# A change to a kernel

A Trainium2 kernel in raw Bass. Each change is traced through the code before it is run; then its result is given, and at the end why.

## The inputs

The reference program's inputs, by name, type and shape:

~~~text
x: float32 [128, 128, 128]
adj: float32 [128, 128, 128]
L0_gnn_Wq: float32 [128, 128]
L0_gnn_bq: float32 [128]
L0_gnn_Wk: float32 [128, 128]
L0_gnn_bk: float32 [128]
L0_gnn_Wv: float32 [128, 128]
L0_gnn_bv: float32 [128]
L0_gnn_Wo: float32 [128, 128]
L0_gnn_bo: float32 [128]
L0_ffn_Wr: float32 [128, 8]
L0_ffn_W1s: float32 [128, 512]
L0_ffn_b1s: float32 [512]
L0_ffn_W2s: float32 [512, 128]
L0_ffn_b2s: float32 [128]
L0_ffn_W1p: float32 [8, 128, 512]
L0_ffn_b1p: float32 [8, 512]
L0_ffn_W2p: float32 [8, 512, 128]
L0_ffn_b2p: float32 [8, 128]
~~~

## The kernel

This version passes the check below. Parts that the changes do not touch are left out, as marked.

~~~python
from contextlib import ExitStack
import concourse.bass as bass
from concourse import mybir
ALU = mybir.AluOpType
ACT = mybir.ActivationFunctionType
AX_X = mybir.AxisListType.X
F32 = mybir.dt.float32
U32 = mybir.dt.uint32
I32 = mybir.dt.int32
F16 = mybir.dt.float16
BF16 = mybir.dt.bfloat16
P = 128
NT = 128
GT = 4
NG = NT // GT
H = 8
HD = 16
VW = HD + 1
NEG = -9000000000000000.0
EPS = 1e-5
E = 8
EA = E + 1
FC = 4
F = FC * P
TOP = 2
SHARED = E
UT = GT * P
NU = TOP * NT * P // UT + E
ROW = P + 2
XS = 64.0
WS = 64.0
HS = 16.0
PS = 1024.0
VS = 16.0
def attention_phase(nc, ctx, d, x_res, x_rows, logits, xT_dram, slots_dram):
    def sb(name, shape, dt=F32):
        return ctx.enter_context(nc.sbuf_tensor(name, shape, dt))
    def ps(name, shape, dt=F32):
        return ctx.enter_context(nc.psum_tensor(name, shape, dt))
    def sem(name):
        return ctx.enter_context(nc.semaphore(name))
# ... lines 42 to 61 left out
    QT = sb("QT", [P, 2, GT * P])
    KT = sb("KT", [P, 2, 2, GT * P])
    V = sb("V", [P, 2, 2, GT, H, VW], F16)
# ... lines 65 to 72 left out
    x16 = sb("x16", [P, GT, 2, P], F16)
# ... lines 74 to 87 left out
    S = ps("S", [P, 4, 512])
    PT = ps("PT", [P, 2, H, P], F16)
    PV = ps("PV", [P, 512])
# ... lines 91 to 97 left out
    loaded = [sem("loaded0"), sem("loaded1")]
# ... lines 99 to 103 left out
    def wait(eng, name, count):
        if not (isinstance(count, int) and count <= 0):
            eng.wait_ge(s[name], count)
    def set_up(eng, g):
        if not isinstance(g, int):
            eng.wait_ge(prep, 4)
    def has(g, off=0, n=NG):
        return not isinstance(g, int) or 0 <= g - off < n
# ... lines 112 to 128 left out
    NCONST = 12
    nc_block = ctx.enter_context(nc.Block())
    @nc_block.sync
    def _(sp):
        for dst, src in ((ident[:], d["ident"]), (parity[:], d["parity"]), (wq[:], d["Wq"]), (wk[:], d["Wk"]),
                         (wv[:], d["Wv"]), (wo[:], d["Wo"]), (wr[:], d["Wr"]),
                         (cols[:, 0:1], d["bq"].unsqueeze(1)), (cols[:, 1:2], d["bk"].unsqueeze(1)),
                         (cols[:, 2:3], d["bv"].unsqueeze(1)),
                         (bo_rows[:], d["bo"].unsqueeze(0).to_broadcast([P, P])),
                         (no_pair[:], d["no_pair"])):
            sp.dma_start(dst, src).then_inc(consts, 16)
        def load(g, q):
            wait(sp, "mask_ready", g - 1)
            sp.dma_start(x_res[:, bass.ds(g * GT, GT), :],
                         d["x"][bass.ds(g * GT, GT)].rearrange("b t c -> t b c")).then_inc(loaded[q], 16)
            sp.dma_start(adj[:, q], d["adj"][bass.ds(g * GT, GT)].rearrange("b t c -> t b c")).then_inc(loaded[q], 16)
        def store_xT(g, q):
            wait(sp, "x2T_sb", g + 1)
            sp.dma_start(xT_dram[bass.ds(g, 1)].rearrange("o p a t -> p o a t"),
                         xT[:, q].unsqueeze(1)).then_inc(xT_stored[q], 16)
        def blank_slots(unit, n):
            sp.dma_start(slots_dram[bass.ds(unit * UT, n * UT), :].rearrange("(j p) c -> p j c", p=P),
                         blank[:].unsqueeze(1).to_broadcast([P, n * GT, ROW])).then_inc(slots_blank, 16)
        load(0, 0)
        load(1, 1)
        load(2, 0)
        load(3, 1)
        loops = NG // 2 - 2
        per_loop = NU // loops
        sp.wait_ge(blank_ready, 2)
        blank_slots(loops * per_loop, NU - loops * per_loop)
        with sp.Fori(2, NG // 2) as r:
            load(2 * r, 0)
            load(2 * r + 1, 1)
            store_xT(2 * r - 4, 0)
            store_xT(2 * r - 3, 1)
            blank_slots((r - 2) * per_loop, per_loop)
        for g in range(NG - 4, NG):
            store_xT(g, g % 2)
        sp.wait_ge(slots_blank, 16 * (loops + 1))
        sp.wait_ge(xT_stored[0], 16 * NG // 2)
        sp.wait_ge(xT_stored[1], 16 * NG // 2)
    def pair_blocks(eng, step):
        step(-1, 1)
        step(0, 0)
        step(1, 1)
        with eng.Fori(1, NG // 2 - 1) as r:
            step(2 * r, 0)
            step(2 * r + 1, 1)
        step(NG - 2, 0)
        step(NG - 1, 1)
        step(NG, 0)
        step(NG + 1, 1)
    @nc_block.gpsimd
    def _(pool):
        pool.wait_ge(consts, 16 * NCONST)
        pool.memset(ones[:], 1.0).then_inc(prep, 1)
        pool.memset(V[:, :, 1, :, :, HD:VW], 0.0)
        pool.memset(V[:, :, 0, :, :, HD:VW], VS).then_inc(prep, 1)
        pool.memset(half[:], -0.5)
        pool.memset(blank[:, 0:P], 0)
        pool.memset(blank[:, P + 1:ROW], 0).then_inc(blank_ready, 1)
        pool.tensor_copy(blank[:, P:P + 1], no_pair[:]).then_inc(blank_ready, 1)
        pool.tensor_copy(ident16[:], ident[:]).then_inc(prep, 1)
        pool.tensor_copy(identb[:], ident[:]).then_inc(prep, 1)
        def norm1(g, q):
            wait(pool, "ln1_stats", g + 1)
            wait(pool, "xT_ps", g)
            pool.tensor_tensor(rs1[:, q], ve1[:, q], half[:], ALU.pow).then_inc(s["rs1_done"], 1)
            xg = x_res[:, bass.ds(g * GT, GT), :]
            pool.wait_ge(s["rs1_done"], 1)
            pool.tensor_tensor(xc[:], xg, mv1[:, q, :, 0:1].to_broadcast([P, GT, P]),
                               ALU.subtract).then_inc(s["xc1_done"], 1)
            wait(pool, "rs1_done", g + 1)
            wait(pool, "xc1_done", g + 1)
            pool.tensor_tensor(xn[:], xc[:], rs1[:, q].unsqueeze(2).to_broadcast([P, GT, P]),
                               ALU.mult).then_inc(s["xn_ready"], 1)
            set_up(pool, g)
            wait(pool, "xn_ready", g + 1)
            if isinstance(g, int) and g == 0:
                pool.wait_ge(prep, 11)
            pool.tensor_tensor(xg, xg, out_bias[:].unsqueeze(1).to_broadcast([P, GT, P]),
                               ALU.add).then_inc(s["bias_added"], 1)
        def split(g):
            wait(pool, "ln2_stats", g + 1)
            wait(pool, "rows_kept", g)
            pool.tensor_tensor(rs2s[:], ve2[:], half[:], ALU.pow).then_inc(s["rs2_done"], 1)
            pool.tensor_tensor(xc2[:], x_res[:, bass.ds(g * GT, GT), :], mv2[:, :, 0:1].to_broadcast([P, GT, P]),
                               ALU.subtract).then_inc(s["xc2_done"], 1)
            wait(pool, "rs2_done", g + 1)
            wait(pool, "xc2_done", g + 1)
            pool.tensor_tensor(xs2[:], xc2[:], rs2s[:].unsqueeze(2).to_broadcast([P, GT, P]),
                               ALU.mult).then_inc(s["xs2_done"], 1)
            set_up(pool, g)
            wait(pool, "x2T_ps", g)
            wait(pool, "xs2_done", g + 1)
            pool.tensor_copy(x16[:, :, 0], xs2[:]).then_inc(s["hi_done"], 1)
            wait(pool, "hi_done", g + 1)
            pool.tensor_tensor(x16[:, :, 1], xs2[:], x16[:, :, 0], ALU.subtract).then_inc(s["split_done"], 1)
            set_up(pool, g)
            wait(pool, "split_done", g + 1)
            pool.tensor_copy(x_rows[:, bass.ds(g * GT, GT), :], x16[:].rearrange("p j a c -> p j (a c)"))\
                .then_inc(s["rows_kept"], 1)
        def step(g, q):
            if isinstance(g, int) and g == -1:
                norm1(0, 0)
            if has(g, 2):
                split(g - 2)
            if has(g, -2):
                norm1(g + 2, q)
        pair_blocks(pool, step)
    @nc_block.vector
    def _(dve):
        dve.wait_ge(consts, 16 * NCONST)
        dve.wait_ge(prep, 4)
        dve.tensor_scalar(wr64[:], wr[:], WS, None, ALU.mult).then_inc(prep, 1)
        dve.tensor_scalar(bv_mat[:], ones[:], cols[:, 2:3], None, ALU.mult).then_inc(prep, 1)
        dve.tensor_scalar(qb[:], cols[:, 0:1], 0.25, None, ALU.mult).then_inc(prep, 1)
        dve.tensor_scalar(kb[:], parity[:], cols[:, 1:2], None, ALU.mult).then_inc(prep, 1)
        dve.wait_ge(prep, 8)
        dve.tensor_copy(wr16[:, 0], wr64[:]).then_inc(prep, 1)
        dve.wait_ge(prep, 9)
        dve.tensor_tensor(wr16[:, 1], wr64[:], wr16[:, 0], ALU.subtract).then_inc(prep, 1)
        dve.wait_ge(bias_ps, 1)
        dve.tensor_tensor(out_bias[:], M0[:, 0:P], bo_rows[:], ALU.add).then_inc(prep, 1)
        def stats1(g, q):
            set_up(dve, g)
            dve.wait_ge(loaded[q], (g // 2 + 1) * 32 if isinstance(g, int) else (g - q) * 16 + 32)
            wait(dve, "xn_ready", g - 1)
            wait(dve, "aggr1", g)
            for j in range(GT):
                last = dve.bn_stats(bn1[:, j, :], x_res[:, g * GT + j, :])
            last.then_inc(s["bn1_done"], 1)
            wait(dve, "bn1_done", g + 1)
            if not isinstance(g, int):
                dve.memset(turn[:], 0.0)
            for j in range(GT):
                last = dve.bn_aggr(mv1[:, q, j, :], bn1[:, j, :])
            last.then_inc(s["aggr1"], 1)
            wait(dve, "aggr1", g + 1)
            dve.tensor_scalar(ve1[:, q], mv1[:, q, :, 1], EPS, None, ALU.add).then_inc(s["ln1_stats"], 1)
        def mask(g, q):
            dve.wait_ge(loaded[q], (g // 2 + 1) * 32 if isinstance(g, int) else (g - q) * 16 + 32)
            wait(dve, "s_ps", (g - 1) * GT if isinstance(g, int) else g * GT - GT)
            dve.tensor_scalar(negmask[:, q], adj[:, q], 0.0, NEG, ALU.is_le, ALU.mult).then_inc(s["mask_ready"], 1)
        def residual_and_stats2(g):
            wait(dve, "out_ps", g + 1)
            wait(dve, "bias_added", g + 1)
            xg = x_res[:, bass.ds(g * GT, GT), :]
            dve.tensor_tensor(xg, M0[:, :].rearrange("p (j c) -> p j c", j=GT), xg, ALU.add).then_inc(s["x2_done"], 1)
            set_up(dve, g)
            wait(dve, "x2_done", g + 1)
# ... lines 281 to 290 left out
            wait(dve, "aggr2", g + 1)
            dve.tensor_scalar(ve2[:], mv2[:, :, 1], EPS, 1.0 / (XS * XS), ALU.add, ALU.mult).then_inc(s["ln2_stats"], 1)
        def normalise(t, j):
            wait(dve, "pv_ps", t + 1)
# ... lines 295 to 297 left out
            if j == 0:
                wait(dve, "aT_ps", t // GT if isinstance(t, int) else t * 0 + t_group(t))
            dve.tensor_tensor(attn[:, j], PVh[:, :, 0:HD], rden[:].unsqueeze(2).to_broadcast([P, H, HD]),
                              ALU.mult).then_inc(s["norm_done"], 1)
        group_now = [0]
        def t_group(t):
            return group_now[0]
# ... lines 305 to 313 left out
        def low_probs(t, b):
            wait(dve, "p_hi", t + 1)
            dve.scalar_tensor_tensor(out=p16[:, b, 1], in0=probs[:, b], scalar=PS, in1=p16[:, b, 0],
                                     op0=ALU.mult, op1=ALU.subtract).then_inc(s["p_lo"], 1)
        def keep_low_transposed(t):
            wait(dve, "pt_ps", t + 1)
            wait(dve, "pv_ps", t)
            dve.tensor_copy(pT16[:, 1], PT[:, 1]).then_inc(s["pt_lo_sb"], 1)
        def low_values(g, q):
            wait(dve, "v_hi", g + 1)
            dve.scalar_tensor_tensor(out=V[:, q, 1, :, :, 0:HD].rearrange("p j h c -> p (j h) c"),
                                     in0=M0[:, :].rearrange("p (j c) -> p j c", c=HD), scalar=VS,
                                     in1=V[:, q, 0, :, :, 0:HD].rearrange("p j h c -> p (j h) c"),
                                     op0=ALU.mult, op1=ALU.subtract).then_inc(s["v_sb"], 1)
        def step(g, q):
            if isinstance(g, int) and g == -1:
# ... lines 330 to 355 left out
    def _(act):
        act.wait_ge(prep, 8)
        def evac(task, g, q):
            if task == "xT":
                wait(act, "xT_ps", g + 1)
                act.activation(xnT[:], M0[:, :], ACT.Copy).then_inc(s["xT_sb"], 1)
            elif task == "Q":
                wait(act, "q_ps", g + 1)
                act.activation(QT[:, q], M0[:, :], ACT.Identity, bias=qb[:], scale=0.25).then_inc(s["q_sb"], 1)
            elif task == "K":
                wait(act, "k_ps", g + 1)
                act.activation(KT[:, q, 0], M0[:, :], ACT.Identity, bias=kb[:, 0:1], scale=parity[:, 0:1])
                act.activation(KT[:, q, 1], M0[:, :], ACT.Identity, bias=kb[:, 1:2],
                               scale=parity[:, 1:2]).then_inc(s["k_sb"], 1)
            elif task == "V":
                wait(act, "v_ps", g + 1)
                act.activation(V[:, q, 0, :, :, 0:HD].rearrange("p j h c -> p (j h) c"),
                               M0[:, :].rearrange("p (j c) -> p j c", c=HD), ACT.Copy, scale=VS).then_inc(s["v_hi"], 1)
            elif task == "aT":
                wait(act, "aT_ps", g + 1)
                act.activation(attnT[:], M0[:, :], ACT.Copy).then_inc(s["aT_sb"], 1)
            elif task == "x2T":
                wait(act, "x2T_ps", g + 1)
                if not isinstance(g, int) or g >= 2:
                    act.wait_ge(xT_stored[q], g * 8 if q == 0 else (g - 1) * 8)
                act.activation(xT[:, q], M16, ACT.Copy).then_inc(s["x2T_sb"], 1)
            elif task == "lg":
                set_up(act, g)
                wait(act, "lg_ps", g + 1)
                act.activation(logits[:, bass.ds(g * GT, GT), :], M0[:, 0:GT * E].rearrange("p (j e) -> p j e", e=E),
                               ACT.Copy, scale=1.0 / (XS * WS)).then_inc(s["lg_sb"], 1)
        def slot_tasks(g, q, j):
            a, b = {0: (("xT", g + 1, 1 - q), ("Q", g + 1, 1 - q)), 1: (("K", g + 1, 1 - q), ("V", g + 1, 1 - q)),
                    2: (("x2T", g - 2, q), ("aT", g - 1, 1 - q)), 3: (("lg", g - 2, q), None)}[j]
            return a, b
        def step(g, q):
            for j in range(GT):
                t = g * GT + j
                a = slot_tasks(g, q, j)[0]
                b = slot_tasks(g, q, j - 1)[1] if j else None
                if has(t, 1, NT):
                    wait(act, "sub_done", t)
                    pr = probs[:, (j - 1) % 2]
                    act.activation(pr, pr, ACT.Exp).then_inc(s["exp_done"], 1)
                    wait(act, "exp_done", t)
                    wait(act, "pt_ps", t - 2)
                    act.activation(p16[:, (j - 1) % 2, 0], pr, ACT.Copy, scale=PS).then_inc(s["p_hi"], 1)
                if b and has(b[1]):
                    evac(*b)
                if has(a[1]):
                    evac(*a)
                if has(t, 1, NT):
                    wait(act, "pt_ps", t)
                    wait(act, "pv_ps", t - 1)
                    act.activation(pT16[:, 0], PT[:, 0], ACT.Copy).then_inc(s["pt_hi_sb"], 1)
        pair_blocks(act, step)
    @nc_block.tensor
    def _(pe):
# ... lines 414 to 459 left out
        def step(g, q):
            for j in range(GT):
# ... lines 462 to 464 left out
                if has(t, 0, NT):
# ... lines 466 to 469 left out
                    for r in range(4):
                        rows = slice(32 * r, 32 * r + 32)
                        pe.matmul(S_heads[:, r], QT[rows, q, j * P:(j + 1) * P], KT[rows, q, :, j * P:(j + 1) * P],
                                  start=True, stop=False)
                    for r in range(4):
# ... lines 475 to 489 left out
                    m0_task(*tasks[0], g)
                if has(t, 1, NT):
                    wait(pe, "p_lo", t)
                    wait(pe, "pt_hi_sb", t - 1)
                    wait(pe, "pt_lo_sb", t - 1)
                    for part in range(2):
                        for h in range(H):
                            mm = pe.transpose(PT[:, part, h], p16[:, (j - 1) % 2, part, h], ident16[:])
                    mm.then_inc(s["pt_ps"], 1)
                if has(tasks[1][1]):
                    m0_task(*tasks[1], g)
        pair_blocks(pe, step)
def router_phase(nc, ctx, d, f, logits, mask, pair_weight, pair_slot, unit_expert):
    def sb(name, shape, dt=F32):
        return ctx.enter_context(nc.sbuf_tensor(name, shape, dt))
    def sem(name):
        return ctx.enter_context(nc.semaphore(name))
    rank_key = sb("rank_key", [P, E])
    before = sb("before", [P, P])
    all_ones = sb("all_ones", [P, P])
    unit_ids = sb("unit_ids", [1, NU])
    pick1 = sb("pick1", [P, NT, E])
    pick2 = sb("pick2", [P, NT, E])
    rest = sb("rest", [P, NT, E])
    eq = sb("eq", [P, NT, E])
    run_a = rest
    run_b = logits
    m1, m2, key, diff, e2, den, slot_f = (sb(f"rt_{n}", [P, NT]) for n in "abcdefg")
    need = sb("need", [P, E])
# ... lines 519 to 526 left out
    w_scaled, w_hi, w_split = sem("w_scaled"), sem("w_hi"), sem("w_split")
    loaded, diff_ready, exp2_ready = sem("rt_loaded"), sem("diff_ready"), sem("exp2_ready")
    routed, counts_ready, totals_ready = sem("routed"), sem("counts_ready"), sem("totals_ready")
    block = ctx.enter_context(nc.Block())
    w_src = [d["W1p"][e] for e in range(E)] + [d["W1s"]] + \
            [d["W2p"][e].rearrange("(c p) d -> p c d", p=P) for e in range(E)] + \
            [d["W2s"].rearrange("(c p) d -> p c d", p=P)]
    def w_parts(n):
        return [f.w1[:, k, n] if n < EA else f.w2[:, k, n - EA].rearrange("p c d -> p (c d)") for k in range(2)]
    def wide(v):
        return v.unsqueeze(2).to_broadcast([P, NT, E])
    def over_tiles(v):
        return v.unsqueeze(1).to_broadcast([P, NT, E])
    @block.sync
    def _(sp):
        sp.dma_start(rank_key[:], d["rank_key"].unsqueeze(0).to_broadcast([P, E])).then_inc(loaded, 16)
        sp.dma_start(before[:], d["before"]).then_inc(loaded, 16)
        sp.dma_start(unit_ids[:], d["unit-ids"].unsqueeze(0)).then_inc(loaded, 16)
        for n, src in enumerate(w_src):
            if n >= FC:
                sp.wait_ge(w_split, n - FC + 1)
            st = f.hid[:, n % FC]
            dst = st if n < EA else st.rearrange("p (c d) -> p c d", c=FC)
            sp.dma_start(dst, src).then_inc(w_loaded[n % FC], 16)
    @block.scalar
    def _(act):
        for n in range(len(w_src)):
            st = f.hid[:, n % FC]
            act.wait_ge(w_loaded[n % FC], 16 * (n // FC + 1))
            act.activation(st, st, ACT.Copy, scale=WS).then_inc(w_scaled, 1)
            act.wait_ge(w_scaled, n + 1)
            act.activation(w_parts(n)[0], st, ACT.Copy).then_inc(w_hi, 1)
            if n == EA:
                act.wait_ge(diff_ready, 1)
                act.activation(e2[:], diff[:], ACT.Exp).then_inc(exp2_ready, 1)
    @block.gpsimd
    def _(pool):
        for n in range(len(w_src)):
            pool.wait_ge(w_hi, n + 1)
            pool.tensor_tensor(w_parts(n)[1], f.hid[:, n % FC], w_parts(n)[0], ALU.subtract).then_inc(w_split, 1)
    @block.tensor
    def _(pe):
        pe.wait_ge(counts_ready, 1)
        pe.matmul(totals[:, 0], before[:], run_b[:, NT - 1, :], start=True, stop=True)
        pe.matmul(totals[:, 1], all_ones[:], run_b[:, NT - 1, :], start=True, stop=True).then_inc(totals_ready, 1)
    @block.vector
    def _(dve):
        steps = [0]
        def then(ins):
            steps[0] += 1
            ins.then_inc(routed, 1)
            dve.wait_ge(routed, steps[0])
        keys = over_tiles(rank_key[:])
        dve.wait_ge(loaded, 48)
        dve.memset(all_ones[:], 1.0)
        for src, top, pick in ((logits, m1, pick1), (rest, m2, pick2)):
            then(dve.tensor_reduce(top[:], src[:], AX_X, ALU.max))
            then(dve.tensor_tensor(eq[:], src[:], wide(top[:]), ALU.is_equal))
            then(dve.tensor_tensor(eq[:], eq[:], keys, ALU.mult))
            then(dve.tensor_reduce(key[:], eq[:], AX_X, ALU.max))
            then(dve.tensor_tensor(pick[:], wide(key[:]), keys, ALU.is_equal))
            if pick is pick1:
                then(dve.scalar_tensor_tensor(out=rest[:], in0=pick1[:], scalar=-3.0e38, in1=logits[:],
                                              op0=ALU.mult, op1=ALU.add))
        dve.tensor_tensor(diff[:], m2[:], m1[:], ALU.subtract).then_inc(diff_ready, 1)
        then(dve.tensor_tensor(run_b[:], pick1[:], pick2[:], ALU.add))
        src, dst, n = run_b, run_a, 1
        while n < NT:
            dve.tensor_copy(dst[:, 0:n], src[:, 0:n])
            then(dve.tensor_tensor(dst[:, n:NT], src[:, n:NT], src[:, 0:NT - n], ALU.add))
            src, dst, n = dst, src, 2 * n
        if src is not run_b:
            then(dve.tensor_copy(run_b[:], src[:]))
        dve.tensor_copy(eq[:, 0], run_b[:, NT - 1]).then_inc(counts_ready, 1)
        dve.wait_ge(totals_ready, 1)
        then(dve.tensor_scalar(need[:], totals[:, 1], float(UT - 1), None, ALU.add))
        then(dve.tensor_copy(need_i[:], need[:]))
        then(dve.tensor_scalar(need_i[:], need_i[:], UT.bit_length() - 1, None, ALU.logical_shift_right))
        then(dve.tensor_copy(need[:], need_i[:]))
        then(dve.memset(first[:, 0:1], 0.0))
        for e in range(1, E):
            then(dve.tensor_tensor(first[:, e:e + 1], first[:, e - 1:e], need[:, e - 1:e], ALU.add))
        then(dve.tensor_tensor(last[:], first[:], need[:], ALU.add))
        then(dve.tensor_scalar(offset[:], first[:], float(UT), -1.0, ALU.mult, ALU.add))
        then(dve.tensor_tensor(offset[:], totals[:, 0], offset[:], ALU.add))
        then(dve.tensor_tensor(run_b[:], run_b[:], over_tiles(offset[:]), ALU.add))
        for k, pick in enumerate((pick1, pick2)):
            then(dve.tensor_tensor(eq[:], pick[:], run_b[:], ALU.mult))
            then(dve.tensor_reduce(slot_f[:], eq[:], AX_X, ALU.add))
            then(dve.tensor_copy(pair_slot[:, :, k], slot_f[:]))
        then(dve.tensor_tensor(passed[:], last[0:1].unsqueeze(1).to_broadcast([1, NU, E]),
                               unit_ids[:].unsqueeze(2).to_broadcast([1, NU, E]), ALU.is_le))
        then(dve.tensor_reduce(expert_f[:], passed[:], AX_X, ALU.add))
        then(dve.tensor_scalar(expert_f[:], expert_f[:], float(E - 1), None, ALU.min))
        then(dve.tensor_copy(unit_expert[:], expert_f[:]))
        dve.wait_ge(exp2_ready, 1)
        then(dve.tensor_scalar(den[:], e2[:], 1.0, None, ALU.add))
        then(dve.reciprocal(pair_weight[:, :, 0], den[:]))
        then(dve.tensor_tensor(pair_weight[:, :, 1], e2[:], pair_weight[:, :, 0], ALU.mult))
        then(dve.tensor_tensor(pick1[:], pick1[:], wide(pair_weight[:, :, 0]), ALU.mult))
        then(dve.tensor_tensor(pick2[:], pick2[:], wide(pair_weight[:, :, 1]), ALU.mult))
        then(dve.tensor_tensor(mask[:, :, 0:E], pick1[:], pick2[:], ALU.add))
        then(dve.memset(mask[:, :, E:EA], 1.0))
class Ffn:
    def __init__(self, nc, ctx):
        def ps(name, shape, dt=F32):
            return ctx.enter_context(nc.psum_tensor(name, shape, dt))
        def sb(name, shape, dt=F32):
            return ctx.enter_context(nc.sbuf_tensor(name, shape, dt))
# ... lines 636 to 643 left out
    def unit_buffers(self, nc, ctx):
        def sb(name, shape, dt=F32):
            return ctx.enter_context(nc.sbuf_tensor(name, shape, dt))
        self.turn = sb("turn", [P, 1])
        self.turn_pool = sb("turn_pool", [P, 2])
        self.h16 = sb("h16", [P, 2, 2, FC, F], F16)
        self.xT = sb("xTu", [P, 2, 2, UT], F16)
    def semaphores(self, nc, ctx, kind):
        def sem(name):
            return ctx.enter_context(nc.semaphore(f"{name}_{kind}"))
        self.xT_ready = [sem("xT_ready0"), sem("xT_ready1")]
        self.z_ps, self.gelu_done, self.hi_done, self.lo_done = sem("z_ps"), sem("gelu"), sem("hhi"), sem("hlo")
        self.y_ps, self.y_read, self.took_wait = sem("y_ps"), sem("y_read"), sem("took_wait")
    def take_wait(self, pool, n):
        if not (isinstance(n, int) and n == 0):
            pool.wait_ge(self.took_wait, n)
        pool.tensor_tensor(self.turn_pool[:, 0:1], self.turn_pool[:, 1:2], self.turn_pool[:, 1:2],
                           ALU.add).then_inc(self.took_wait, 1)
    def hidden(self, pe, u, e, b):
        for c in range(FC):
            if not (isinstance(u, int) and u == 0):
                pe.wait_ge(self.gelu_done, u * FC + (c + 1 - FC))
            for n, (k, m) in enumerate(((0, 0), (0, 1), (1, 0))):
                mm = pe.matmul(self.Z[:, c], self.w1[:, k, :, c * P:(c + 1) * P][:, e, :], self.xT[:, b, m],
                               start=n == 0, stop=n == 2)
            mm.then_inc(self.z_ps, 1)
    def output(self, pe, u, e, b):
        pe.wait_ge(self.lo_done, u * FC + FC)
        if not (isinstance(u, int) and u < 2):
            pe.wait_ge(self.y_read, u - 1)
        for j in range(GT):
            for c in range(FC):
                for n, (k, m) in enumerate(((0, 0), (0, 1), (1, 0))):
                    mm = pe.matmul(self.Y[:, b, j], self.h16[:, b, k, c, j * P:(j + 1) * P], self.w2[:, m, e, c],
                                   start=c == 0 and n == 0, stop=c == FC - 1 and n == 2)
        mm.then_inc(self.y_ps, 1)
    def activate(self, act, u, e, b):
        def hi(c):
            act.wait_ge(self.gelu_done, u * FC + c + 1)
            if c == 0 and not (isinstance(u, int) and u < 2):
                act.wait_ge(self.y_ps, u - 1)
            act.activation(self.h16[:, b, 0, c], self.hid[:, c], ACT.Copy, scale=HS).then_inc(self.hi_done, 1)
        for c in range(FC):
            act.wait_ge(self.z_ps, u * FC + c + 1)
            if not (isinstance(u, int) and u == 0):
                act.wait_ge(self.lo_done, u * FC + (c + 1 - FC))
            if c:
                hi(c - 1)
            else:
                act.activation(self.turn[:], self.b1[:, 0, 0:1], ACT.Copy)
            act.activation(self.hid[:, c], self.Z[:, c], ACT.Gelu, bias=self.b1[:, e, c:c + 1],
                           scale=1.0 / (XS * WS)).then_inc(self.gelu_done, 1)
        hi(FC - 1)
    def lows(self, dve, u, b, after=None):
        for c in range(FC):
            dve.wait_ge(self.hi_done, u * FC + c + 1)
            dve.scalar_tensor_tensor(out=self.h16[:, b, 1, c], in0=self.hid[:, c], scalar=HS,
                                     in1=self.h16[:, b, 0, c], op0=ALU.mult, op1=ALU.subtract).then_inc(self.lo_done, 1)
            if after:
                after(c)
def shared_phase(nc, ctx, d, f, x_res, x_rows, mask, pair_slot, xT_dram, slots_dram):
    def sb(name, shape, dt=F32):
        return ctx.enter_context(nc.sbuf_tensor(name, shape, dt))
    def sem(name):
        return ctx.enter_context(nc.semaphore(name))
    rows = sb("rows", [P, TOP * GT, ROW], U32)
    row_slot = sb("row_slot", [P, TOP * GT], U32)
    pair_ids = sb("pair_ids", [P, NT, TOP], U32)
    identc = sb("identc", [P, P])
    b1_rows = sb("b1_rows", [EA * FC, P])
    b2 = sb("b2", [EA, P])
    mask_u = sb("mask_u", [P, GT, EA])
    maskT = sb("maskT", [EA, UT])
    f.semaphores(nc, ctx, "s")
    c_loaded = sem("c_loaded")
    b1_ps, b1_sb = sem("b1_ps"), sem("b1_sb")
    mask_copied, mt_ps, mt_sb, bias_ps, bias_done = (sem(n) for n in ("mask_copied", "mt_ps", "mt_sb", "bi_ps", "bi_done"))
    rows_ready = sem("rows_ready")
    turn_set = sem("turn_set")
    row_sent = [sem(f"row_sent{i}") for i in range(TOP * GT)]
    block = ctx.enter_context(nc.Block())
    U = NG
    @block.sync
    def _(sp):
        sp.dma_start(identc[:], d["ident"]).then_inc(c_loaded, 16)
        sp.dma_start(b1_rows[0:E * FC], d["b1p"].rearrange("e (c p) -> (e c) p", p=P)).then_inc(c_loaded, 16)
        sp.dma_start(b1_rows[E * FC:EA * FC], d["b1s"].rearrange("(c p) -> c p", p=P)).then_inc(c_loaded, 16)
        sp.dma_start(b2[0:E], d["b2p"]).then_inc(c_loaded, 16)
        sp.dma_start(b2[E:EA], d["b2s"].unsqueeze(0)).then_inc(c_loaded, 16)
        sp.dma_start(pair_ids[:], d["pair-ids"]).then_inc(c_loaded, 16)
        def load(u, b):
            if not (isinstance(u, int) and u < 2):
                sp.wait_ge(f.z_ps, u * FC - FC)
            sp.dma_start(f.xT[:, b].unsqueeze(1), xT_dram[bass.ds(u, 1)].rearrange("o p a t -> p o a t"))\
                .then_inc(f.xT_ready[b], 16)
        load(0, 0)
        load(1, 1)
        with sp.Fori(1, U // 2) as r:
            load(2 * r, 0)
            load(2 * r + 1, 1)
    @block.gpsimd
    def _(pool):
        def send(u):
            for n in range(TOP * GT):
                if n % TOP == 0:
                    pool.wait_ge(rows_ready, u * GT + n // TOP + 1)
                    f.take_wait(pool, u * GT + n // TOP)
                pool.indirect_dma_start(slots_dram, bass.IndirectOffsetOnAxis(ap=row_slot[:, n:n + 1], axis=0),
                                        rows[:, n], None).then_inc(row_sent[n], 16)
        pool.memset(f.turn_pool[:], 0.0).then_inc(turn_set, 1)
        pool.wait_ge(turn_set, 1)
        send(0)
        with pool.Fori(1, U) as u:
            send(u)
        for n in range(TOP * GT):
            pool.wait_ge(row_sent[n], 16 * U)
    @block.tensor
    def _(pe):
        pe.wait_ge(c_loaded, 16 * 6)
        pe.transpose(f.B6[:, 0:EA * FC], b1_rows[:], identc[0:EA * FC, 0:EA * FC]).then_inc(b1_ps, 1)
        pe.wait_ge(b1_sb, 1)
        def unit(u, b):
            pe.wait_ge(mask_copied, u + 1)
            if not (isinstance(u, int) and u == 0):
                pe.wait_ge(mt_sb, u)
            for j in range(GT):
                mm = pe.transpose(f.B6[0:EA, j * P:(j + 1) * P], mask_u[:, j], identc[:])
            mm.then_inc(mt_ps, 1)
            pe.wait_ge(f.xT_ready[b], u * 8 + 16 if b == 0 else u * 8 + 8)
            f.hidden(pe, u, SHARED, b)
            pe.wait_ge(mt_sb, u + 1)
            if not (isinstance(u, int) and u == 0):
                pe.wait_ge(bias_done, u)
            for j in range(GT):
                mm = pe.matmul(f.B7[:, j * P:(j + 1) * P], maskT[:, j * P:(j + 1) * P], b2[:], start=True, stop=True)
            mm.then_inc(bias_ps, 1)
            if not (isinstance(u, int) and u == 0):
                f.output(pe, u - 1, SHARED, 1 - b)
        unit(0, 0)
        unit(1, 1)
        unit(2, 0)
        unit(3, 1)
        with pe.Fori(2, U // 2) as r:
            unit(2 * r, 0)
            unit(2 * r + 1, 1)
        f.output(pe, U - 1, SHARED, 1)
    @block.scalar
    def _(act):
        act.wait_ge(b1_ps, 1)
        act.activation(f.b1[:].rearrange("p e c -> p (e c)"), f.B6[:, 0:EA * FC], ACT.Copy).then_inc(b1_sb, 1)
        def unit(u, b):
            act.wait_ge(mt_ps, u + 1)
            if not (isinstance(u, int) and u == 0):
                act.wait_ge(bias_ps, u)
            act.activation(maskT[:], f.B6[0:EA, :], ACT.Copy).then_inc(mt_sb, 1)
            f.activate(act, u, SHARED, b)
        unit(0, 0)
        unit(1, 1)
        with act.Fori(1, U // 2) as r:
            unit(2 * r, 0)
            unit(2 * r + 1, 1)
    @block.vector
    def _(dve):
        dve.wait_ge(c_loaded, 16 * 6)
        def copy(dst, src):
            return dve.tensor_scalar(dst, src, 1.0, None, ALU.mult)
        def stage_rows(u, j):
            for k in range(TOP):
                n = j * TOP + k
                if not (isinstance(u, int) and u == 0):
                    dve.wait_ge(row_sent[n], u * 16)
                t = bass.ds(u * GT + j, 1)
                copy(rows[:, n:n + 1, 0:P].bitcast(F16), x_rows[:, t, :])
                copy(rows[:, n, P:P + 1], pair_ids[:, t, k])
                ins = copy(row_slot[:, n:n + 1], pair_slot[:, t, k])
            ins.then_inc(rows_ready, 1)
        def mask_copy(u):
            if not (isinstance(u, int) and u == 0):
                dve.wait_ge(mt_ps, u)
            copy(mask_u[:], mask[:, bass.ds(u * GT, GT), :]).then_inc(mask_copied, 1)
        def bias_add(u):
            dve.wait_ge(bias_ps, u + 1)
            xg = x_res[:, bass.ds(u * GT, GT), :]
            dve.tensor_tensor(xg, f.B7[:, :].rearrange("p (j c) -> p j c", j=GT), xg, ALU.add).then_inc(bias_done, 1)
        def add(u, b):
            dve.wait_ge(f.y_ps, u + 1)
            dve.wait_ge(bias_done, u + 1)
            xg = x_res[:, bass.ds(u * GT, GT), :].rearrange("p j c -> p (j c)")
            dve.scalar_tensor_tensor(out=xg, in0=f.Y[:, b].rearrange("p j c -> p (j c)"), scalar=1.0 / (HS * WS),
                                     in1=xg, op0=ALU.mult, op1=ALU.add).then_inc(f.y_read, 1)
        def unit(u, b):
            mask_copy(u)
            f.lows(dve, u, b, after=lambda c: stage_rows(u, c))
            bias_add(u)
            if not (isinstance(u, int) and u == 0):
                add(u - 1, 1 - b)
        dve.memset(rows[:, :, P + 1:ROW], 0)
        unit(0, 0)
        unit(1, 1)
        with dve.Fori(1, U // 2) as r:
            unit(2 * r, 0)
            unit(2 * r + 1, 1)
        add(U - 1, 1)
def routed_phase(nc, ctx, d, f, x_rows, unit_expert, slots_dram, pairs_dram):
    def sem(name):
        return ctx.enter_context(nc.semaphore(name))
    f.semaphores(nc, ctx, "r")
    spare = x_rows[:, :, :].rearrange("p t c -> p (t c)")
    NIN = 4
    slot_rows = [spare[:, 2 * n * GT * ROW:2 * (n + 1) * GT * ROW].bitcast(U32).rearrange("p (j c) -> p j c", c=ROW)
                 for n in range(NIN)]
    at = 2 * NIN * GT * ROW
    y_sb = [spare[:, at + n * 2 * UT:at + (n + 1) * 2 * UT].bitcast(F32).rearrange("p (j c) -> p j c", c=P)
            for n in range(NIN)]
    at += NIN * 2 * UT
    ident16 = spare[:, at:at + P]
    at += P
    pair_of = [spare[:, at + n * 2 * GT:at + (n + 1) * 2 * GT].bitcast(U32) for n in range(NIN)]
    numbers_kept = sem("numbers_kept")
    loaded = [sem(f"slots_in{n}") for n in range(NIN)]
    sent = [sem(f"y_sent{n}") for n in range(NIN)]
    id_loaded, id_ready, t_ps, t_sb = sem("id_loaded"), sem("id_ready"), sem("t_ps"), sem("t_sb")
    block = ctx.enter_context(nc.Block())
    U = NU
    T16 = f.B6[:, :].bitcast(F16).rearrange("p (a t) -> p a t", a=2)
    def quads(eng, unit):
        for u in range(NIN):
            unit(u, u)
        with eng.Fori(1, U // NIN - 1) as r:
            for n in range(NIN):
                unit(NIN * r + n, n)
        for n in range(NIN):
            unit(U - NIN + n, n)
    def turns(u, n):
        return (u - n) * (16 // NIN)
    def early(u, n=0):
        return isinstance(u, int) and u < n
    @block.sync
    def _(sp):
        sp.dma_start(f.hid[:, 0, 0:P], d["ident"]).then_inc(id_loaded, 16)
        def load(u, n):
            if not early(u, NIN):
                sp.wait_ge(numbers_kept, u + 1 - NIN)
            sp.dma_start(slot_rows[n], slots_dram[bass.ds(u * UT, UT), :].rearrange("(j p) c -> p j c", p=P))\
                .then_inc(loaded[n], 16)
        quads(sp, load)
    @block.gpsimd
    def _(pool):
        def send(u, n):
            pool.wait_ge(f.y_read, u + 1)
            f.take_wait(pool, u)
            for j in range(GT):
                pool.indirect_dma_start(
                    pairs_dram,
                    bass.IndirectOffsetOnAxis(ap=pair_of[n][:, j:j + 1], axis=0),
                    y_sb[n][:, j], None,
                    bounds_check=TOP * NT * P - 1, oob_is_err=False).then_inc(sent[n], 16)
        quads(pool, send)
        for n in range(NIN):
            pool.wait_ge(sent[n], 16 * GT * U // NIN)
    @block.tensor
    def _(pe):
        pe.wait_ge(id_ready, 1)
        experts = {}
        def turn(u, n):
            pe.wait_ge(loaded[n], turns(u, n) + 16)
            if not early(u, 1):
                pe.wait_ge(t_sb, u)
            for part in range(2):
                for j in range(GT):
                    mm = pe.transpose(T16[:, part, j * P:(j + 1) * P], slot_rows[n][:, j, part * P // 2:(part + 1) * P // 2].bitcast(F16),
                                      ident16)
            mm.then_inc(t_ps, 1)
        def expert(u):
            return pe.value_load(unit_expert[0:1, bass.ds(u, 1)], min_val=0, max_val=E - 1)
        turn(0, 0)
        def unit(u, n):
            if not (isinstance(u, int) and u == U - 1):
                turn(u + 1, (n + 1) % NIN)
            pe.wait_ge(t_sb, u + 1)
            f.hidden(pe, u, expert(u), n % 2)
            if not early(u, 1):
                f.output(pe, u - 1, expert(u - 1), 1 - n % 2)
        quads(pe, unit)
        f.output(pe, U - 1, expert(U - 1), 1)
    @block.scalar
    def _(act):
        def unit(u, n):
            e = act.value_load(unit_expert[0:1, bass.ds(u, 1)], min_val=0, max_val=E - 1)
            f.activate(act, u, e, n % 2)
        quads(act, unit)
    @block.vector
    def _(dve):
        dve.wait_ge(id_loaded, 16)
        dve.tensor_copy(ident16, f.hid[:, 0, 0:P]).then_inc(id_ready, 1)
        dve.wait_ge(id_ready, 1)
        def keep_xT(u, n):
            dve.wait_ge(t_ps, u + 1)
            if not early(u, 2):
                dve.wait_ge(f.z_ps, u * FC - FC)
            dve.tensor_copy(f.xT[:, n % 2], T16).then_inc(t_sb, 1)
        def keep_y(u, n):
            dve.wait_ge(f.y_ps, u + 1)
            if not early(u, NIN):
                dve.wait_ge(sent[n], turns(u, n) * GT)
            dve.tensor_scalar(y_sb[n], f.Y[:, n % 2], 1.0 / (HS * WS), None, ALU.mult).then_inc(f.y_read, 1)
        def keep_numbers(u, n):
            dve.wait_ge(t_sb, u + 1)
            if not early(u, NIN):
                dve.wait_ge(sent[n], turns(u, n) * GT)
            dve.tensor_scalar(pair_of[n], slot_rows[n][:, :, P], 1.0, None, ALU.mult).then_inc(numbers_kept, 1)
        keep_xT(0, 0)
        def unit(u, n):
            if not (isinstance(u, int) and u == U - 1):
                keep_xT(u + 1, (n + 1) % NIN)
            f.lows(dve, u, n % 2)
            keep_numbers(u, n)
            if not early(u, 1):
                keep_y(u - 1, (n - 1) % NIN)
        quads(dve, unit)
        keep_y(U - 1, NIN - 1)
def combine_phase(nc, ctx, x_res, pair_weight, pairs_dram, out):
    def sem(name):
        return ctx.enter_context(nc.semaphore(name))
    CT = 8
    NB = 3
    y = ctx.enter_context(nc.sbuf_tensor("y_pairs", [P, NB, TOP, CT, P], F32))
    loaded = [sem(f"pairs_in{n}") for n in range(NB)]
# ... lines 972 to 976 left out
    def _(sp):
        for i in range(steps):
            if i >= NB:
                sp.wait_ge(both_added, i - NB + 1)
            for k in range(TOP):
                sp.dma_start(y[:, i % NB, k], pairs[:, k, i * CT:(i + 1) * CT, :]).then_inc(loaded[i % NB], 16)
    @block.scalar
    def _(act):
        for i in range(steps):
            act.wait_ge(both_added, i + 1)
            act.dma_start(out[i * CT:(i + 1) * CT].rearrange("b t c -> t b c"),
                          x_res[:, i * CT:(i + 1) * CT, :]).then_inc(stored, 16)
        act.wait_ge(stored, 16 * steps)
    @block.vector
    def _(dve):
        for i in range(steps):
            dve.wait_ge(loaded[i % NB], 16 * TOP * (i // NB + 1))
            for k in range(TOP):
                if k:
                    dve.wait_ge(first_added, i + 1)
                for t in range(CT):
                    xt = x_res[:, i * CT + t, :]
                    ins = dve.scalar_tensor_tensor(out=xt, in0=y[:, i % NB, k, t],
                                                   scalar=pair_weight[:, i * CT + t, k:k + 1], in1=xt,
                                                   op0=ALU.mult, op1=ALU.add)
                ins.then_inc(both_added if k else first_added, 1)
def build(nc, d, out):
    xT_dram = nc.dram_tensor("xT_dram", (NG, P, 2, UT), F16).ap()
    slots_dram = nc.dram_tensor("slots_dram", (NU * UT, ROW), U32).ap()
    pairs_dram = nc.dram_tensor("pairs_dram", (TOP * NT * P, P), F32).ap()
    with ExitStack() as whole:
        def sb(name, shape, dt=F32, ctx=whole):
            return ctx.enter_context(nc.sbuf_tensor(name, shape, dt))
        x_res = sb("x_res", [P, NT, P])
        pair_weight = sb("pair_weight", [P, NT, TOP])
        with ExitStack() as mid:
            mask = sb("mask", [P, NT, EA], ctx=mid)
            pair_slot = sb("pair_slot", [P, NT, TOP], U32, ctx=mid)
            unit_expert = sb("unit_expert", [1, NU], I32, ctx=mid)
            x_rows = sb("x_rows", [P, NT, 2 * P], F16, ctx=mid)
            logits = mask[:, :, 0:E]
            with ExitStack() as ctx:
                attention_phase(nc, ctx, d, x_res, x_rows, logits, xT_dram, slots_dram)
            f = Ffn(nc, mid)
            with ExitStack() as ctx:
                router_phase(nc, ctx, d, f, logits, mask, pair_weight, pair_slot, unit_expert)
            f.unit_buffers(nc, mid)
            with ExitStack() as ctx:
                shared_phase(nc, ctx, d, f, x_res, x_rows, mask, pair_slot, xT_dram, slots_dram)
            with ExitStack() as ctx:
                routed_phase(nc, ctx, d, f, x_rows, unit_expert, slots_dram, pairs_dram)
        with ExitStack() as ctx:
            combine_phase(nc, ctx, x_res, pair_weight, pairs_dram, out)
_INS = ["x", "adj"] + ["L0_gnn_" + n for n in ("Wq", "bq", "Wk", "bk", "Wv", "bv", "Wo", "bo")] + \
       ["L0_ffn_" + n for n in ("Wr", "W1s", "b1s", "W2s", "b2s", "W1p", "b1p", "W2p", "b2p")]
def kernel(**inputs):
    import numpy as _np
    import concourse.bacc as _bacc
    from concourse import mybir as _mybir
    from concourse.bass_utils import run_bass_kernel_spmd as _run
    nc = _bacc.Bacc("TRN2", target_bir_lowering=False, num_devices=1)
    arrays = {n: _np.ascontiguousarray(inputs[n]) for n in _INS}
    arrays["ident"] = _np.eye(P, dtype=_np.float32)
    even = (_np.arange(P) % 32 < HD).astype(_np.float32)
    arrays["parity"] = _np.stack([even, 1 - even], 1)
    arrays["before"] = _np.triu(_np.ones((P, P), _np.float32), 1)
    arrays["unit-ids"] = _np.arange(NU, dtype=_np.float32)
    pair = (_np.arange(NT)[None, :, None] * P + _np.arange(P)[:, None, None]
            + _np.arange(TOP)[None, None, :] * NT * P)
    arrays["pair-ids"] = pair.astype(_np.uint32)
    arrays["no_pair"] = _np.full((P, 1), TOP * NT * P, _np.uint32)
    arrays["rank_key"] = (E - _np.arange(E)).astype(_np.float32)
    fed, d = {}, {}
    for name, a in arrays.items():
        fed[f"in_{name}_dram"] = a
        d[name.split("_")[-1] if name in _INS else name] = nc.dram_tensor(
            f"in_{name}_dram", a.shape, _mybir.dt.from_np(a.dtype), kind="ExternalInput").ap()
    out = nc.dram_tensor("out_0_dram", (NT, P, P), _mybir.dt.float32, kind="ExternalOutput").ap()
    build(nc, d, out)
    r = _run(nc, [fed], core_ids=[0])
    return r.results[0]["out_0_dram"]
~~~

## The check

Each version is built for the chip and then run in the instruction-level simulator with its race detector on. The run must end, and the outputs must be finite and agree with the reference within bounds. A version can fail by a data race, a semaphore race, a deadlock, NaN or inf, wrong values, a read of memory that it has not written, or a refusal by the build. The simulator fills memory that was never written with NaN and refuses most reads of bytes that still belong to an earlier tile.

## Change 1, to the kernel above

~~~diff
--- before.py
+++ after.py
@@ -227,7 +227,7 @@
             pool.tensor_tensor(x16[:, :, 1], xs2[:], x16[:, :, 0], ALU.subtract).then_inc(s["split_done"], 1)
             set_up(pool, g)
             wait(pool, "split_done", g + 1)
-            pool.tensor_copy(x_rows[:, bass.ds(g * GT, GT), :], x16[:].rearrange("p j a c -> p j (a c)"))\
+            pool.tensor_copy(x_rows[:, bass.ds(g * GT, GT), 0:2 * P], x16[:].rearrange("p j a c -> p j (a c)"))\
                 .then_inc(s["rows_kept"], 1)
         def step(g, q):
             if isinstance(g, int) and g == -1:
@@ -499,7 +499,7 @@
                 if has(tasks[1][1]):
                     m0_task(*tasks[1], g)
         pair_blocks(pe, step)
-def router_phase(nc, ctx, d, f, logits, mask, pair_weight, pair_slot, unit_expert):
+def router_phase(nc, ctx, d, f, logits, mask, pair_weight, pair_slot, unit_expert, row_words):
     def sb(name, shape, dt=F32):
         return ctx.enter_context(nc.sbuf_tensor(name, shape, dt))
     def sem(name):
@@ -539,6 +539,7 @@
         return v.unsqueeze(1).to_broadcast([P, NT, E])
     @block.sync
     def _(sp):
+        sp.dma_start(row_words[:, :, P:P + 2], d["row-ids"]).then_inc(loaded, 16)
         sp.dma_start(rank_key[:], d["rank_key"].unsqueeze(0).to_broadcast([P, E])).then_inc(loaded, 16)
         sp.dma_start(before[:], d["before"]).then_inc(loaded, 16)
         sp.dma_start(unit_ids[:], d["unit-ids"].unsqueeze(0)).then_inc(loaded, 16)
@@ -577,7 +578,7 @@
             ins.then_inc(routed, 1)
             dve.wait_ge(routed, steps[0])
         keys = over_tiles(rank_key[:])
-        dve.wait_ge(loaded, 48)
+        dve.wait_ge(loaded, 64)
         dve.memset(all_ones[:], 1.0)
         for src, top, pick in ((logits, m1, pick1), (rest, m2, pick2)):
             then(dve.tensor_reduce(top[:], src[:], AX_X, ALU.max))
@@ -694,21 +695,16 @@
             act.activation(self.hid[:, c], self.Z[:, c], ACT.Gelu, bias=self.b1[:, e, c:c + 1],
                            scale=1.0 / (XS * WS)).then_inc(self.gelu_done, 1)
         hi(FC - 1)
-    def lows(self, dve, u, b, after=None):
+    def lows(self, dve, u, b):
         for c in range(FC):
             dve.wait_ge(self.hi_done, u * FC + c + 1)
             dve.scalar_tensor_tensor(out=self.h16[:, b, 1, c], in0=self.hid[:, c], scalar=HS,
                                      in1=self.h16[:, b, 0, c], op0=ALU.mult, op1=ALU.subtract).then_inc(self.lo_done, 1)
-            if after:
-                after(c)
-def shared_phase(nc, ctx, d, f, x_res, x_rows, mask, pair_slot, xT_dram, slots_dram):
+def shared_phase(nc, ctx, d, f, x_res, row_words, mask, pair_slot, xT_dram, slots_dram):
     def sb(name, shape, dt=F32):
         return ctx.enter_context(nc.sbuf_tensor(name, shape, dt))
     def sem(name):
         return ctx.enter_context(nc.semaphore(name))
-    rows = sb("rows", [P, TOP * GT, ROW], U32)
-    row_slot = sb("row_slot", [P, TOP * GT], U32)
-    pair_ids = sb("pair_ids", [P, NT, TOP], U32)
     identc = sb("identc", [P, P])
     b1_rows = sb("b1_rows", [EA * FC, P])
     b2 = sb("b2", [EA, P])
@@ -718,9 +714,9 @@
     c_loaded = sem("c_loaded")
     b1_ps, b1_sb = sem("b1_ps"), sem("b1_sb")
     mask_copied, mt_ps, mt_sb, bias_ps, bias_done = (sem(n) for n in ("mask_copied", "mt_ps", "mt_sb", "bi_ps", "bi_done"))
-    rows_ready = sem("rows_ready")
-    turn_set = sem("turn_set")
-    row_sent = [sem(f"row_sent{i}") for i in range(TOP * GT)]
+    turn_set, ids_moved = sem("turn_set"), sem("ids_moved")
+    NS = 8
+    row_sent = [sem(f"row_sent{i}") for i in range(NS)]
     block = ctx.enter_context(nc.Block())
     U = NG
     @block.sync
@@ -730,7 +726,6 @@
         sp.dma_start(b1_rows[E * FC:EA * FC], d["b1s"].rearrange("(c p) -> c p", p=P)).then_inc(c_loaded, 16)
         sp.dma_start(b2[0:E], d["b2p"]).then_inc(c_loaded, 16)
         sp.dma_start(b2[E:EA], d["b2s"].unsqueeze(0)).then_inc(c_loaded, 16)
-        sp.dma_start(pair_ids[:], d["pair-ids"]).then_inc(c_loaded, 16)
         def load(u, b):
             if not (isinstance(u, int) and u < 2):
                 sp.wait_ge(f.z_ps, u * FC - FC)
@@ -743,23 +738,24 @@
             load(2 * r + 1, 1)
     @block.gpsimd
     def _(pool):
-        def send(u):
-            for n in range(TOP * GT):
-                if n % TOP == 0:
-                    pool.wait_ge(rows_ready, u * GT + n // TOP + 1)
-                    f.take_wait(pool, u * GT + n // TOP)
-                pool.indirect_dma_start(slots_dram, bass.IndirectOffsetOnAxis(ap=row_slot[:, n:n + 1], axis=0),
-                                        rows[:, n], None).then_inc(row_sent[n], 16)
         pool.memset(f.turn_pool[:], 0.0).then_inc(turn_set, 1)
         pool.wait_ge(turn_set, 1)
-        send(0)
-        with pool.Fori(1, U) as u:
-            send(u)
-        for n in range(TOP * GT):
-            pool.wait_ge(row_sent[n], 16 * U)
+        for k in range(TOP):
+            for t in range(NT):
+                n = k * NT + t
+                if n >= NS:
+                    pool.wait_ge(row_sent[n % NS], 16 * (n // NS))
+                pool.indirect_dma_start(slots_dram, bass.IndirectOffsetOnAxis(ap=pair_slot[:, t, k:k + 1], axis=0),
+                                        row_words[:, t, :], None).then_inc(row_sent[n % NS], 16)
+            for m in range(NS):
+                pool.wait_ge(row_sent[m], 16 * (k + 1) * NT // NS)
+            if k + 1 < TOP:
+                pool.tensor_tensor(row_words[:, :, P:P + 1], row_words[:, :, P:P + 1], row_words[:, :, P + 1:P + 2],
+                                   ALU.add).then_inc(ids_moved, 1)
+                pool.wait_ge(ids_moved, 1)
     @block.tensor
     def _(pe):
-        pe.wait_ge(c_loaded, 16 * 6)
+        pe.wait_ge(c_loaded, 16 * 5)
         pe.transpose(f.B6[:, 0:EA * FC], b1_rows[:], identc[0:EA * FC, 0:EA * FC]).then_inc(b1_ps, 1)
         pe.wait_ge(b1_sb, 1)
         def unit(u, b):
@@ -804,23 +800,11 @@
             unit(2 * r + 1, 1)
     @block.vector
     def _(dve):
-        dve.wait_ge(c_loaded, 16 * 6)
-        def copy(dst, src):
-            return dve.tensor_scalar(dst, src, 1.0, None, ALU.mult)
-        def stage_rows(u, j):
-            for k in range(TOP):
-                n = j * TOP + k
-                if not (isinstance(u, int) and u == 0):
-                    dve.wait_ge(row_sent[n], u * 16)
-                t = bass.ds(u * GT + j, 1)
-                copy(rows[:, n:n + 1, 0:P].bitcast(F16), x_rows[:, t, :])
-                copy(rows[:, n, P:P + 1], pair_ids[:, t, k])
-                ins = copy(row_slot[:, n:n + 1], pair_slot[:, t, k])
-            ins.then_inc(rows_ready, 1)
+        dve.wait_ge(c_loaded, 16 * 5)
         def mask_copy(u):
             if not (isinstance(u, int) and u == 0):
                 dve.wait_ge(mt_ps, u)
-            copy(mask_u[:], mask[:, bass.ds(u * GT, GT), :]).then_inc(mask_copied, 1)
+            dve.tensor_scalar(mask_u[:], mask[:, bass.ds(u * GT, GT), :], 1.0, None, ALU.mult).then_inc(mask_copied, 1)
         def bias_add(u):
             dve.wait_ge(bias_ps, u + 1)
             xg = x_res[:, bass.ds(u * GT, GT), :]
@@ -833,11 +817,10 @@
                                      in1=xg, op0=ALU.mult, op1=ALU.add).then_inc(f.y_read, 1)
         def unit(u, b):
             mask_copy(u)
-            f.lows(dve, u, b, after=lambda c: stage_rows(u, c))
+            f.lows(dve, u, b)
             bias_add(u)
             if not (isinstance(u, int) and u == 0):
                 add(u - 1, 1 - b)
-        dve.memset(rows[:, :, P + 1:ROW], 0)
         unit(0, 0)
         unit(1, 1)
         with dve.Fori(1, U // 2) as r:
@@ -1013,16 +996,17 @@
             mask = sb("mask", [P, NT, EA], ctx=mid)
             pair_slot = sb("pair_slot", [P, NT, TOP], U32, ctx=mid)
             unit_expert = sb("unit_expert", [1, NU], I32, ctx=mid)
-            x_rows = sb("x_rows", [P, NT, 2 * P], F16, ctx=mid)
+            x_rows = sb("x_rows", [P, NT, 2 * ROW], F16, ctx=mid)
+            row_words = x_rows[:, :, :].rearrange("p t c -> p (t c)").bitcast(U32).rearrange("p (t c) -> p t c", c=ROW)
             logits = mask[:, :, 0:E]
             with ExitStack() as ctx:
                 attention_phase(nc, ctx, d, x_res, x_rows, logits, xT_dram, slots_dram)
             f = Ffn(nc, mid)
             with ExitStack() as ctx:
-                router_phase(nc, ctx, d, f, logits, mask, pair_weight, pair_slot, unit_expert)
+                router_phase(nc, ctx, d, f, logits, mask, pair_weight, pair_slot, unit_expert, row_words)
             f.unit_buffers(nc, mid)
             with ExitStack() as ctx:
-                shared_phase(nc, ctx, d, f, x_res, x_rows, mask, pair_slot, xT_dram, slots_dram)
+                shared_phase(nc, ctx, d, f, x_res, row_words, mask, pair_slot, xT_dram, slots_dram)
             with ExitStack() as ctx:
                 routed_phase(nc, ctx, d, f, x_rows, unit_expert, slots_dram, pairs_dram)
         with ExitStack() as ctx:
@@ -1041,9 +1025,8 @@
     arrays["parity"] = _np.stack([even, 1 - even], 1)
     arrays["before"] = _np.triu(_np.ones((P, P), _np.float32), 1)
     arrays["unit-ids"] = _np.arange(NU, dtype=_np.float32)
-    pair = (_np.arange(NT)[None, :, None] * P + _np.arange(P)[:, None, None]
-            + _np.arange(TOP)[None, None, :] * NT * P)
-    arrays["pair-ids"] = pair.astype(_np.uint32)
+    token = _np.arange(NT)[None, :] * P + _np.arange(P)[:, None]
+    arrays["row-ids"] = _np.stack([token, _np.full((P, NT), NT * P)], 2).astype(_np.uint32)
     arrays["no_pair"] = _np.full((P, 1), TOP * NT * P, _np.uint32)
     arrays["rank_key"] = (E - _np.arange(E)).astype(_np.float32)
     fed, d = {}, {}
~~~

### Trace

1. The diff, in order.
 - `split`: the destination of the `rows_kept` copy becomes `x_rows[..., 0:2 * P]`.
 - `router_phase`: new argument `row_words`. A new SP DMA writes `row_words[:, :, P:P + 2]` from `d["row-ids"]` and increments `loaded`; the DVE wait goes from 48 to 64.
 - `Ffn.lows`: the `after` hook is gone.
 - `shared_phase`: `rows`, `row_slot`, `pair_ids`, `rows_ready` and the `pair_ids` DMA are gone. `row_sent` still has 8 semaphores (`NS`), and `ids_moved` is new.
 - GpSimd in that phase: 256 unrolled scatters straight from `row_words`, indexed by `pair_slot`, with an integer add between the two passes.
 - PE and DVE: the `c_loaded` waits become `16 * 5`. `stage_rows` and the `rows` memset go, and `mask_copy` has `copy` inlined.
 - `build`: `x_rows` is `[P, NT, 2 * ROW]`, with a U32 view `row_words`.
 - `kernel`: `row-ids` replaces `pair-ids`.

2. Shape of the view. `x_rows` has 128 × 260 = 33280 F16 elements per partition. As U32 that is 16640 = 128 × 130, so `c=ROW` divides it exactly. Tile t starts at word 130t. F16 columns 0:256 are words 0..127, and columns 256:260 are words 128 and 129, which is `P:P + 2`. The attention copy therefore writes words 0..127 of every tile and the new DMA writes the other two. All 130 words have a writer.

3. Attention copy. The output is `[P, 4, 256]` with tile step 260 F16 elements, and the input is `[P, 4, 256]`. Both are SBUF operands, and every later step stays inside one partition's row. Groups 0..31 cover tiles 0..127. Legal and complete.

4. Host array. `token` is `[P, NT]` = t·128 + p; stacked with 16384 it is `[P, NT, 2]`, the destination's shape, both uint32. The key `"row-ids"` is not in `_INS`, so it enters `d` under that name. No printed line still uses `d["pair-ids"]`.

5. The DMA on SP. Each run is 2 words, 8 bytes, so 128 × 128 = 16384 runs. With 128 partitions on 16 engines that is 1024 runs per engine plus a completion, far below the 65,535 per engine that the Trainium skill gives for this queue. The last dim is contiguous and there is no cast. It is slow but legal as far as the printed code shows. Any separate builder cap on total descriptors is one the Trainium skill does not state.

6. Count on `loaded`: four DMAs of 16 make 64, and DVE waits for 64. An intermediate value would not identify which DMA landed, but only the full total is awaited. The weight DMAs use `w_loaded`. Thus the ids have landed before DVE can finish the router block, and the scatters belong to the next block.

7. Are the other inputs of the scatter ready? `pair_slot[:, :, k]` is written by `then(dve.tensor_copy(pair_slot[:, :, k], slot_f[:]))`, and `then` waits for each completion. The x words come from `split`, two blocks earlier. Before the change DVE read both tensors in this block; now a GpSimd-issued DMA reads them. The hand-over in either case is the end of a `Block`, across which the kernel also reuses memory, for instance router buffers for shared ones.

8. Scatter operands. `pair_slot[:, t, k:k + 1]` is `[P, 1]` U32; `row_words[:, t, :]` is `[P, 130]` U32, contiguous per partition; `slots_dram` is U32 with 130 columns. No cast occurs. The routed phase already scatters from a bitcast view of this same tensor, `y_sb[n][:, j]`, with indices from the bitcast `pair_of[n]`, so a view as source is an accepted form.

9. Semaphores of the scatters. n = 0..7 issue without waits. n = 8 waits `row_sent[0]` ≥ 16, its one earlier use. n = 127 uses semaphore 7 and waits 16·15 = 240. After k = 0, `16 * 1 * 128 // 8` = 256 on each: 16 uses of 16, exact. n = 128 waits 16·16 = 256, already met. n = 255 waits 16·31 = 496, and the last drain waits 512. Only one DMA per semaphore is in flight, so no other increment can satisfy a wait.

10. Does the id change race with the scatters? The first pass reads word P of every tile. All eight semaphores stand at 256 before the `tensor_tensor`, so every one has finished. The add then increments `ids_moved`, and `pool.wait_ge(ids_moved, 1)` precedes n = 128. This is ordered on both sides.

11. Value and legality of the add. All three operands are U32 views in SBUF; the output equals in0 exactly, and in1 is the adjacent word. The Trainium skill says a GpSimd add with 32-bit integer inputs and output is exact. Even through fp32 the maximum, 16383 + 16384 = 32767, is exact. The second pass carries token + 16384, the number the old `pair` array held for k = 1.

12. The consumer. The routed phase transposes words 0:64 and 64:128 and reads word `P` as the pair number. Word P+1 now holds 16384 instead of 0; no printed line of the routed phase computes with it. Blank rows still have 32768 at word P, which the bounds check drops. No finding.

13. Lost `take_wait`. The old scatters had it after a wait, in a loop with register counts. Does its absence leave a scatter unordered? The new waits are constants on the issuing GpSimd queue, and a semaphore wait is held by the issuing sequencer before dispatch. `turn_pool` is still zeroed and awaited through `turn_set`, so the routed phase's `take_wait` reads written bytes.

14. Removed DVE waits. Those on `row_sent` protected only `rows` and `row_slot`, which are gone. `lows` keeps `hi_done`; overwriting `h16[:, b, 1, c]` stays behind `y_ps` through the wait in `hi(0)`. `bias_add(u)` and `add(u - 1)` touch different groups of `x_res`. `mask_copy` still waits `mt_ps`. Five DMAs remain on `c_loaded` (identc, two of b1_rows, two of b2): 80, matching both waits. `lows` has no other caller that passes `after`.

15. Reuse of `x_rows`. GpSimd drains all `row_sent` to 512 inside the shared block, so the routed phase overwrites `spare` only afterwards. Its use, 4160 + 4096 + 128 + 32 = 8416 F16 elements, fits in 33280.

16. Space, with `x_rows` up by 1024 bytes. Base: 65536 + 66560 + 1024 + 4608 + 1024 + 288 = 139040. `Ffn.__init__` is left out; from use, w1 and w2 at 18432 each, hid 8192, b1 144 give 184240. Router, with its smaller buffers inferred: about 24064, so 208304, under about 212,800. Shared: 184240 + 20492 + 3728 = 208460, where the old version needed about 212652. Attention's declarations are mostly left out; sizes inferred from use give roughly 209 KB, so growth of 1024 probably fits, but that total cannot be formed.

17. Weighing. No ordering, count or value fault was found. The riskiest new access is the in-place add to word P between two passes of scatters; the drain of all eight `row_sent` semaphores to 256 and the `ids_moved` wait close it. What remains is a build refusal, over attention's space or the 16384-run DMA, with no printed line showing either. The forecast is a pass.

Verdict before the run: it passes the check (chance of passing: 81 in 100).

### Result

The version passed the check.

## Why change 1 passed

A near version read memory that it had not written, or went out of bounds:

~~~text
RuntimeError: Attempt to read data for sbuf tensor turn_pool (id: 88) accessed memory that's potentially conflicting with
  - before (line 504, 
~~~

From that version to this one:

~~~diff
--- before.py
+++ after.py
@@ -715,5 +715,5 @@
     b1_ps, b1_sb = sem("b1_ps"), sem("b1_sb")
     mask_copied, mt_ps, mt_sb, bias_ps, bias_done = (sem(n) for n in ("mask_copied", "mt_ps", "mt_sb", "bi_ps", "bi_done"))
-    ids_moved = sem("ids_moved")
+    turn_set, ids_moved = sem("turn_set"), sem("ids_moved")
     NS = 8
     row_sent = [sem(f"row_sent{i}") for i in range(NS)]
@@ -739,4 +739,6 @@
     @block.gpsimd
     def _(pool):
+        pool.memset(f.turn_pool[:], 0.0).then_inc(turn_set, 1)
+        pool.wait_ge(turn_set, 1)
         for k in range(TOP):
             for t in range(NT):
~~~

The change removes every scatter's `take_wait` from the shared phase, and with it that phase's use of `turn_pool`. It does not remove the tile's need for a first write: the routed phase still calls `f.take_wait(pool, u)`, whose `tensor_tensor` reads `self.turn_pool[:, 1:2]`. Column 1 has no other printed writer, since `take_wait` itself writes only `turn_pool[:, 0:1]`.

The line that keeps this right is `pool.memset(f.turn_pool[:], 0.0).then_inc(turn_set, 1)`, followed by `pool.wait_ge(turn_set, 1)`. The near version lacked both, and its run stopped on a read of `turn_pool` that conflicts with `before`, a tensor of `router_phase`. `unit_buffers` allocates `turn_pool` after the router's stack has closed, so its bytes can be ones `before` held; without the memset they still count as `before`'s. The message is cut off, so the reading instruction is not named; `take_wait` in the routed phase is likely, being the only printed reader left.

The new scatters hold by their own counts. All eight `row_sent` stand at 256 before the add rewrites word `P`, and `pool.wait_ge(ids_moved, 1)` precedes the second pass, so neither pass sees the other's ids.

The trace in hindsight. The forecast was right. Steps 9 and 10 close the scatter order, and step 13 closes the near version's fault: it says "`turn_pool` is still zeroed and awaited through `turn_set`". Step 17 nevertheless ranks the add as the riskiest access and leaves the memset unmentioned.

Recounted: 16·15 = 240, 16·31 = 496, 512 at the drain, 16384 runs, 8416 elements.

Step 16 rests on the left-out `Ffn.__init__`, router and attention declarations, and its sizes there are guesses. The pass settles that space suffices and that the 16384-run DMA builds; how that DMA behaves on the chip is not run.

To carry over. When a change removes one phase's use of a shared scratch tile, check whether a later phase still reads it and whether the removed code held its only first write.
